# A change to a kernel

A Trainium2 kernel in raw Bass. Each change is traced through the code before it is run; then its result is given, and at the end why.

## The inputs

From the reference program:

~~~python
kernel_name = 'mk_perceiver_d1_seqx_r8_3b9205'
~~~

The reference program's inputs, by name, type and shape:

~~~text
x: float32 [32, 64, 512]
ctx_4096: float32 [32, 128, 512]
L0_xattn_Wq_d: float32 [512, 64]
L0_xattn_W_qk: float32 [64, 512]
L0_xattn_Wkv_d: float32 [512, 32]
L0_xattn_Wv_u: float32 [32, 512]
L0_attn_Wqkv: float32 [512, 384]
L0_attn_bqkv: float32 [384]
L0_attn_Wo: float32 [128, 512]
L0_attn_bo: float32 [512]
L0_ffn_weight: float32 [512, 512]
L0_ffn_hadamard: float32 [512, 512]
~~~

## The kernel

This version passes the check below.

~~~python
from contextlib import ExitStack
import numpy as np
import concourse.bass as bass
from concourse import mybir
F32 = mybir.dt.float32
BF16 = mybir.dt.bfloat16
ALU = mybir.AluOpType
ACT = mybir.ActivationFunctionType
AX = mybir.AxisListType
P = 128
B, SQ, SKV, E = 32, 64, 128, 512
PAIRS = B // 2
EC = E // P
NH, LAT = 16, 32
LQ = E // 8
D2 = E // 4
EPS = 1e-5
ROUND = 1.5 * 2.0 ** 23
QMAX, QMIN, FLOOR = 7.0, -8.0, 1e-5
def perceiver_kernel(nc, x_rows, x_cols, ctx_cols, wq_d, w_qk, wkv_d, wv_u, wqkv, bqkv, wo, bo, weight, hadamard, out):
    with ExitStack() as ctx:
        def sb(name, shape, dt=F32):
            return ctx.enter_context(nc.sbuf_tensor(name, shape, dt))
        def sem(name):
            return ctx.enter_context(nc.semaphore(name))
        wq_raw = sb("wq_raw", [P, EC, LQ])
        wq_c = sb("wq_c", [P, EC, LQ])
        wkv_s = sb("wkv_s", [P, EC, LAT])
        wqk2 = sb("wqk2", [P, E])
        wv_bd = sb("wv_bd", [P, EC, P])
        wqkv_s = sb("wqkv_s", [P, EC, 3 * D2])
        b_qkv = sb("b_qkv", [P, 3])
        wo_s = sb("wo_s", [P, E])
        bo_row = sb("bo_row", [P, E])
        bv_wide = sb("bv_wide", [P, P])
        const_row = sb("const_row", [P, E])
        had_s = sb("had_s", [P, EC, E])
        w_rows = sb("w_rows", [P, EC, E])
        w_neg = sb("w_neg", [P, E])
        tern = sb("tern", [P, EC, E], BF16)
        tern_t = sb("tern_t", [P, EC, E], BF16)
        w_abs = sb("w_abs", [P, EC])
        w_scale = sb("w_scale", [P, EC])
        w_half = sb("w_half", [P, EC])
        w_nhalf = sb("w_nhalf", [P, EC])
        w_wide = sb("w_wide", [P, EC, P])
        scale_row = sb("scale_row", [P, E])
        ident = sb("ident", [P, P])
        ident_b = sb("ident_b", [P, P], BF16)
        fold = sb("fold", [P, LAT])
        fold4 = sb("fold4", [P, 4, LAT])
        mean_w = sb("mean_w", [P, P])
        power = sb("power", [P, 1])
        score_scale = sb("score_scale", [P, 1])
        xt = sb("xt", [P, 2, EC, P])
        ct = sb("ct", [P, 2, EC, 2 * SKV])
        xr = sb("xr", [P, 2, E])
        stat1 = sb("stat1", [P, 6])
        mv1 = sb("mv1", [P, 2])
        var1 = sb("var1", [P, 1])
        rstd1 = sb("rstd1", [P, 1])
        rstd1_d = sb("rstd1_d", [P, 2])
        cq = sb("cq", [P, P])
        ckv_p = sb("ckv_p", [P, 2 * SKV])
        ckv_t = sb("ckv_t", [P, 2, SKV])
        q_t = sb("q_t", [P, 2, EC, SQ])
        ckv_n = sb("ckv_n", [P, 2, 2, LAT])
        mx = sb("mx", [P, 2, 8])
        prob = sb("prob", [P, 2, 8, SKV])
        prob_t = sb("prob_t", [P, 2, 8, P])
        sum_a = sb("sum_a", [P, 2, 8])
        rsum = sb("rsum", [P, EC, 4])
        u_t = sb("u_t", [P, EC, P])
        xm = sb("xm", [P, NH, LAT])
        x2 = sb("x2", [P, E])
        stat2 = sb("stat2", [P, 6])
        mv2 = sb("mv2", [P, 2])
        aux2 = sb("aux2", [P, 2])
        rstd2 = sb("rstd2", [P, 1])
        x2n = sb("x2n", [P, E])
        x2b = sb("x2b", [P, E])
        x2t = sb("x2t", [P, EC, P])
        q2 = sb("q2", [P, P])
        k2 = sb("k2", [P, P])
        v2 = sb("v2", [P, P])
        mx2 = sb("mx2", [P, 1])
        s2s = sb("s2s", [P, SQ])
        p2 = sb("p2", [P, P])
        sum2 = sb("sum2", [P, 1])
        rsum2 = sb("rsum2", [P, 1])
        p2t = sb("p2t", [P, P])
        o2t = sb("o2t", [P, P])
        x3 = sb("x3", [P, 2, E])
        stat3 = sb("stat3", [P, 6])
        mv3 = sb("mv3", [P, 2])
        aux3 = sb("aux3", [P, 2])
        rstd3 = sb("rstd3", [P, 1])
        x3n = sb("x3n", [P, E])
        x3t = sb("x3t", [P, EC, P])
        amax = sb("amax", [P, 1])
        qscale = sb("qscale", [P, 1])
        qinv = sb("qinv", [P, 1])
        z = sb("z", [P, E])
        qi = sb("qi", [P, E], BF16)
        qi_t = sb("qi_t", [P, EC, P], BF16)
        prod = sb("prod", [P, E])
        res = sb("res", [P, 2, E])
        ps = ctx.enter_context(nc.psum_tensor("ps", [P, 8, 512], F32))
        W0, W1, W2, W3 = 4, 5, 6, 7
        qit_bank = ps[:, W3, :].bitcast(BF16)[:, 0:E]
        ld_w = {k: sem("ld_" + k) for k in ("wq", "wkv", "wqk", "wv", "wqkv", "b", "wo", "w", "had")}
        ld_xt = [sem(f"ld_xt{i}") for i in range(2)]
        ld_ct = [sem(f"ld_ct{i}") for i in range(2)]
        ld_xr = [sem(f"ld_xr{i}") for i in range(2)]
        res_free = [sem(f"res_free{i}") for i in range(2)]
        (consts_set, ident_set, zero_wv, mean_made, wq_ready, wabs_done, wscale_done, whalf_done, neg_done,
         tern_done, ternt_made, ternt_read, fold_made, wide_done, row_made, row_read, cb_made, const_ready, bvw_done) = [sem(n) for n in (
            "consts_set", "ident_set", "zero_wv", "mean_made", "wq_ready", "wabs_done", "wscale_done", "whalf_done",
            "neg_done", "tern_done", "ternt_made", "ternt_read", "fold_made", "wide_done", "row_made", "row_read", "cb_made",
            "const_ready", "bvw_done")]
        names = ("cq", "ckvp", "ckvt", "qt", "ckvn", "s", "u", "xo", "x2t", "qkv", "s2", "p2t", "o2t", "wo", "x3t",
                 "had", "qit", "int")
        made = {k: sem("made_" + k) for k in names}
        read = {k: sem("read_" + k) for k in names}
        pt_made, pt_read = sem("pt_made"), [sem("pt_read_act"), sem("pt_read_dve")]
        done = {k: sem("done_" + k) for k in (
            "stat1", "mv1", "var1", "rstd1", "rstd1d", "mx", "exp", "rsum", "xm", "stat2", "mv2", "aux2", "rstd2", "x2n",
            "x2b", "mx2", "s2s", "exp2", "rsum2", "stat3", "mv3", "aux3", "rstd3", "x3n", "amax", "qscale", "qinv", "z",
            "qi", "res")}
        def after(eng, s, pair, per=1):
            if isinstance(pair, int) and pair < 0:
                return
            eng.wait_ge(s, (pair + 1) * per)
        def pipeline(eng, body):
            body(0, 0, 0, True, False, False, False)
            body(1, 0, 1, True, True, False, False)
            body(2, 1, 0, True, True, True, False)
            body(3, 1, 1, True, True, True, True)
            with eng.Fori(2, PAIRS // 2) as j:
                body(j * 2, j, 0, True, True, True, True)
                body(j * 2 + 1, j, 1, True, True, True, True)
            body(PAIRS, PAIRS // 2, 0, False, True, True, True)
            body(PAIRS + 1, PAIRS // 2, 1, False, False, True, True)
            body(PAIRS + 2, PAIRS // 2 + 1, 0, False, False, False, True)
        def pt_copy(eng, copy, a, g):
            eng.wait_ge(pt_made, a * 4 + g + 1)
            after(eng, made["u"], a - 1)
            return copy(prob_t[:, g // 2, 4 * (g % 2):4 * (g % 2) + 4, :],
                        ps[:, g, :].rearrange("p (i t) -> p i t", i=4))
        block = ctx.enter_context(nc.Block())
        @block.sync
        def _(sp):
            def load(pair, par):
                after(sp, made["cq"], pair - 2)
                sp.dma_start(xt[:, par], x_cols[bass.ds(pair, 1)].rearrange("o p c t -> (o p) c t")).then_inc(ld_xt[par], 16)
                after(sp, made["ckvp"], pair - 2)
                sp.dma_start(ct[:, par], ctx_cols[bass.ds(pair, 1)].rearrange("o p c t -> (o p) c t")).then_inc(ld_ct[par], 16)
                after(sp, read["xo"], pair - 2)
                sp.dma_start(xr[:, par], x_rows[bass.ds(pair, 1)].rearrange("o p e -> (o p) e")).then_inc(ld_xr[par], 16)
            def store(pair, par):
                after(sp, done["res"], pair)
                sp.dma_start(out[bass.ds(pair, 1)].rearrange("o p e -> (o p) e"), res[:, par]).then_inc(res_free[par], 16)
            sp.dma_start(wq_raw[:], wq_d.rearrange("(c p) n -> p c n", p=P)).then_inc(ld_w["wq"], 16)
            sp.dma_start(wkv_s[:], wkv_d.rearrange("(c p) n -> p c n", p=P)).then_inc(ld_w["wkv"], 16)
            load(0, 0)
            for r in range(2):
                sp.dma_start(wqk2[64 * r:64 * r + 64, :], w_qk).then_inc(ld_w["wqk"], 16)
            sp.dma_start(w_rows[:], weight.rearrange("(c p) n -> p c n", p=P)).then_inc(ld_w["w"], 16)
            load(1, 1)
            sp.wait_ge(zero_wv, 1)
            for r in range(4):
                sp.dma_start(wv_bd[32 * r:32 * r + 32, :, 32 * r:32 * r + 32],
                             wv_u.rearrange("l (c r d) -> l c r d", c=EC, r=4)[:, :, r, :]).then_inc(ld_w["wv"], 16)
            for s in range(3):
                sp.dma_start(b_qkv[:, s:s + 1], bqkv.rearrange("(s p o) -> s p o", p=P, o=1)[s]).then_inc(ld_w["b"], 16)
            sp.dma_start(bo_row[:], bo.rearrange("(o n) -> o n", o=1).to_broadcast([P, E])).then_inc(ld_w["b"], 16)
            sp.dma_start(wo_s[:], wo).then_inc(ld_w["wo"], 16)
            sp.dma_start(wqkv_s[:], wqkv.rearrange("(c p) n -> p c n", p=P)).then_inc(ld_w["wqkv"], 16)
            sp.dma_start(had_s[:], hadamard.rearrange("(c p) n -> p c n", p=P)).then_inc(ld_w["had"], 16)
            load(2, 0)
            load(3, 1)
            with sp.Fori(2, PAIRS // 2) as j:
                load(j * 2, 0)
                store(j * 2 - 4, 0)
                load(j * 2 + 1, 1)
                store(j * 2 - 3, 1)
            for p in range(PAIRS - 4, PAIRS):
                store(p, p % 2)
            for par in range(2):
                sp.wait_ge(res_free[par], 16 * (1 + PAIRS // 2))
        @block.gpsimd
        def _(pool):
            nc.gpsimd.memset(mean_w[:], 1.0 / E).then_inc(consts_set, 1)
            nc.gpsimd.memset(power[:], -0.5).then_inc(consts_set, 1)
            nc.gpsimd.memset(score_scale[:], float(LAT) ** -0.5).then_inc(consts_set, 1)
            nc.gpsimd.memset(ident[:], 0.0).then_inc(ident_set, 1)
            nc.gpsimd.memset(ident_b[:], 0.0).then_inc(ident_set, 1)
            nc.gpsimd.memset(p2[:], 0.0).then_inc(consts_set, 1)
            pool.wait_ge(ident_set, 2)
            for m in (ident, ident_b):
                nc.gpsimd.affine_select(out=m[:], in_=m[:], compare_op=ALU.not_equal, fill=1.0, base=0,
                                        pattern=[[-1, P]], channel_multiplier=1).then_inc(ident_set, 1)
            nc.gpsimd.memset(wv_bd[:], 0.0).then_inc(zero_wv, 1)
            pool.wait_ge(consts_set, 4)
            for par in range(2):
                nc.gpsimd.memset(res[:, par, 0:1], 0.0).then_inc(res_free[par], 16)
            def body(n, k, par, has_n, has_n1, has_n2, has_n3):
                n1, n2, n3 = n - 1, n - 2, n - 3
                if has_n2:
                    after(pool, done["aux3"], n2)
                    after(pool, made["x3t"], n2 - 1)
                    nc.gpsimd.tensor_tensor(rstd3[:], aux3[:, 0:1], power[:], ALU.pow).then_inc(done["rstd3"], 1)
                    pool.wait_ge(consts_set, 4)
                    after(pool, done["rstd3"], n2)
                    nc.gpsimd.tensor_scalar(x3n[:], x3[:, par], aux3[:, 1:2], rstd3[:], ALU.add, ALU.mult)\
                        .then_inc(done["x3n"], 1)
                if has_n:
                    after(pool, done["var1"], n)
                    after(pool, done["rstd1d"], n - 1)
                    nc.gpsimd.tensor_tensor(rstd1[:], var1[:], power[:], ALU.pow).then_inc(done["rstd1"], 1)
                    after(pool, done["rstd1"], n)
                    after(pool, done["exp"], n - 1, 2)
                    for bb in range(2):
                        for half in range(2):
                            rows = slice(64 * bb, 64 * bb + 64)
                            last = nc.gpsimd.tensor_tensor(rstd1_d[64 * half:64 * half + 64, bb:bb + 1],
                                                           rstd1[rows, :], score_scale[rows, :], ALU.mult)
                    last.then_inc(done["rstd1d"], 1)
                    after(pool, done["rstd1d"], n)
                if has_n3:
                    after(pool, read["int"], n3)
                    pool.wait_ge(res_free[1 - par], (k - 1 if par == 0 else k) * 16)
                    nc.gpsimd.tensor_tensor(res[:, 1 - par], prod[:], x3[:, 1 - par], ALU.add).then_inc(done["res"], 1)
                if has_n1:
                    after(pool, done["aux2"], n1)
                    after(pool, made["x2t"], n1 - 1)
                    nc.gpsimd.tensor_tensor(rstd2[:], aux2[:, 0:1], power[:], ALU.pow).then_inc(done["rstd2"], 1)
                    pool.wait_ge(consts_set, 4)
                    after(pool, done["rstd2"], n1)
                    nc.gpsimd.tensor_scalar(x2n[:], x2[:], aux2[:, 1:2], rstd2[:], ALU.add, ALU.mult)\
                        .then_inc(done["x2n"], 1)
                    if isinstance(n1, int) and n1 == 0:
                        pool.wait_ge(const_ready, 1)
                    after(pool, read["wo"], n1 - 1)
                    nc.gpsimd.tensor_tensor(x2b[:], x2[:], const_row[:], ALU.add).then_inc(done["x2b"], 1)
            pipeline(pool, body)
        @block.scalar
        def _(act):
            def copy(dst, src):
                return nc.scalar.activation(dst, src, ACT.Copy)
            def exp_a(n, bb):
                act.wait_ge(read["s"], n * 2 + 1 + bb)
                for i in range(8):
                    last = nc.scalar.activation(prob[:, bb, i], prob[:, bb, i], ACT.Exp, scale=rstd1_d[:, bb:bb + 1],
                                                accum_out=sum_a[:, bb, i:i + 1])
                last.then_inc(done["exp"], 1)
            def body(n, k, par, has_n, has_n1, has_n2, has_n3):
                n1, n2 = n - 1, n - 2
                if has_n:
                    after(act, made["cq"], n)
                    after(act, made["qt"], n - 1)
                    copy(cq[:], ps[:, W2, 0:P]).then_inc(read["cq"], 1)
                if has_n1:
                    pt_copy(act, copy, n1, 0).then_inc(pt_read[0], 1)
                if has_n2:
                    after(act, done["s2s"], n2)
                    after(act, made["p2t"], n2 - 1)
                    after(act, done["rsum2"], n2 - 1)
                    for bb in range(2):
                        h = slice(64 * bb, 64 * bb + 64)
                        last = nc.scalar.activation(p2[h, h], s2s[h, :], ACT.Exp, scale=float(D2) ** -0.5,
                                                    accum_out=sum2[h, :])
                        last.then_inc(done["exp2"], 1)
                if has_n:
                    after(act, made["ckvp"], n)
                    after(act, made["ckvt"], n - 1)
                    copy(ckv_p[:], ps[:, W0, 0:2 * SKV]).then_inc(read["ckvp"], 1)
                if has_n1:
                    pt_copy(act, copy, n1, 2).then_inc(pt_read[0], 1)
                if has_n2:
                    after(act, made["p2t"], n2)
                    after(act, made["o2t"], n2 - 1)
                    copy(p2t[:], ps[:, W1, 0:P]).then_inc(read["p2t"], 1)
                if has_n:
                    after(act, made["ckvt"], n)
                    after(act, made["s"], n - 1, 2)
                    copy(ckv_t[:], ps[:, W0, 0:2 * SKV].rearrange("p (b k) -> p b k", b=2)).then_inc(read["ckvt"], 1)
                    after(act, made["qt"], n)
                    copy(q_t[:], ps[:, W2, :].rearrange("p (c b q) -> p b c q", c=EC, b=2)).then_inc(read["qt"], 1)
                if has_n2:
                    after(act, made["o2t"], n2)
                    after(act, made["wo"], n2 - 1)
                    copy(o2t[:], ps[:, W1, 0:P]).then_inc(read["o2t"], 1)
                if has_n:
                    act.wait_ge(ld_w["b"], 64)
                    after(act, made["ckvn"], n)
                    after(act, made["u"], n - 2)
                    copy(ckv_n[:, par], ps[:, W0, 0:2 * LAT].rearrange("p (b l) -> p b l", b=2))\
                        .then_inc(read["ckvn"], 1)
                if has_n1:
                    after(act, made["u"], n1)
                    after(act, made["xo"], n1 - 1)
                    copy(u_t[:], ps[:, W0, :].rearrange("p (c t) -> p c t", c=EC)).then_inc(read["u"], 1)
                if has_n2:
                    after(act, made["x3t"], n2)
                    after(act, made["had"], n2 - 1)
                    copy(x3t[:], ps[:, W1, :].rearrange("p (c t) -> p c t", c=EC)).then_inc(read["x3t"], 1)
                if has_n1:
                    after(act, made["x2t"], n1)
                    after(act, made["qkv"], n1 - 1)
                    copy(x2t[:], ps[:, W2, :].rearrange("p (c t) -> p c t", c=EC)).then_inc(read["x2t"], 1)
                if has_n:
                    after(act, done["rstd1d"], n)
                    after(act, done["rsum"], n1)
                    exp_a(n, 0)
                if has_n1:
                    after(act, made["qkv"], n1)
                    after(act, made["s2"], n1 - 1)
                    after(act, made["o2t"], n1 - 1)
                    nc.scalar.activation(q2[:], ps[:, W0, 0:P], ACT.Identity, bias=b_qkv[:, 0:1])
                    nc.scalar.activation(k2[:], ps[:, W0, P:2 * P], ACT.Identity, bias=b_qkv[:, 1:2])
                    copy(v2[:], ps[:, W0, 2 * P:3 * P]).then_inc(read["qkv"], 1)
                if has_n:
                    exp_a(n, 1)
            pipeline(act, body)
        @block.vector
        def _(dve):
            V = nc.vector
            dve.wait_ge(mean_made, 1)
            V.tensor_tensor(wq_c[:], wq_raw[:], ps[:, W0, 0:LQ].unsqueeze(1).to_broadcast([P, EC, LQ]),
                            ALU.subtract).then_inc(wq_ready, 1)
            dve.wait_ge(ident_set, 4)
            V.tensor_reduce(fold[:], ident[:].rearrange("p (r l) -> p l r", r=4), AX.X, ALU.add).then_inc(fold_made, 1)
            dve.wait_ge(fold_made, 1)
            V.tensor_copy(fold4[:], fold[:].unsqueeze(1).to_broadcast([P, 4, LAT])).then_inc(fold_made, 1)
            def ternary_scales():
                dve.wait_ge(ld_w["w"], 16)
                V.tensor_reduce(w_abs[:], w_rows[:], AX.X, ALU.add, apply_absolute_value=True).then_inc(wabs_done, 1)
                dve.wait_ge(wabs_done, 1)
                V.tensor_scalar(w_scale[:], w_abs[:], 1.0 / E, FLOOR, ALU.mult, ALU.max).then_inc(wscale_done, 1)
                dve.wait_ge(wscale_done, 1)
                V.tensor_scalar(w_half[:], w_scale[:], 0.5, None, ALU.mult)
                V.tensor_scalar(w_nhalf[:], w_scale[:], -0.5, None, ALU.mult).then_inc(whalf_done, 1)
                V.tensor_copy(w_wide[:], w_scale[:].unsqueeze(2).to_broadcast([P, EC, P])).then_inc(wide_done, 1)
            def ternary_weights():
                dve.wait_ge(whalf_done, 1)
                for c in range(EC):
                    if c:
                        dve.wait_ge(tern_done, c)
                    V.tensor_scalar(w_neg[:], w_rows[:, c, :], w_nhalf[:, c:c + 1], None, ALU.is_lt)\
                        .then_inc(neg_done, 1)
                    dve.wait_ge(neg_done, c + 1)
                    V.scalar_tensor_tensor(tern[:, c, :], w_rows[:, c, :], w_half[:, c:c + 1], w_neg[:], ALU.is_gt,
                                           ALU.subtract).then_inc(tern_done, 1)
            def set_tern_t(half):
                dve.wait_ge(ternt_made, half + 1)
                V.tensor_copy(tern_t[:, 2 * half:2 * half + 2, :],
                              ps[:, W1 if half == 0 else W3, :].bitcast(BF16).rearrange("p (c o) -> p c o", c=2))\
                    .then_inc(ternt_read, 1)
            def stats(src, stat, mv, aux, key, pair):
                V.bn_stats(stat[:], src).then_inc(done["stat" + key], 1)
                dve.wait_ge(ld_w["w"], 16)
                after(dve, done["stat" + key], pair)
                V.bn_aggr(mv[:], stat[:]).then_inc(done["mv" + key], 1)
                after(dve, done["mv" + key], pair)
                after(dve, done["x" + key + "n"], pair - 1)
                V.tensor_scalar(aux[:, 1:2], mv[:, 0:1], -1.0, None, ALU.mult)
                V.tensor_scalar(aux[:, 0:1], mv[:, 1:2], EPS, None, ALU.add).then_inc(done["aux" + key], 1)
            def body(n, k, par, has_n, has_n1, has_n2, has_n3):
                n1, n2, n3 = n - 1, n - 2, n - 3
                if has_n3:
                    after(dve, made["had"], n3)
                    V.tensor_reduce(amax[:], ps[:, W3, :], AX.X, ALU.max, apply_absolute_value=True)\
                        .then_inc(done["amax"], 1)
                    after(dve, done["amax"], n3)
                    after(dve, read["int"], n3 - 1)
                    V.tensor_scalar(qscale[:], amax[:], FLOOR, 1.0 / QMAX, ALU.max, ALU.mult)\
                        .then_inc(done["qscale"], 1)
                    after(dve, done["qscale"], n3)
                    V.reciprocal(qinv[:], qscale[:]).then_inc(done["qinv"], 1)
                    after(dve, done["qinv"], n3)
                    V.tensor_scalar(z[:], ps[:, W3, :], qinv[:], ROUND, ALU.mult, ALU.add).then_inc(read["had"], 1)
                    after(dve, read["had"], n3)
                    after(dve, made["qit"], n3 - 1)
                    V.tensor_scalar(qi[:], z[:], ROUND, QMAX, ALU.subtract, ALU.min).then_inc(done["qi"], 1)
                if has_n2:
                    after(dve, made["s2"], n2)
                    V.tensor_reduce(mx2[:], ps[:, W1, 0:SQ], AX.X, ALU.max).then_inc(done["mx2"], 1)
                    after(dve, done["mx2"], n2)
                    after(dve, done["exp2"], n2 - 1, 2)
                    V.tensor_scalar(s2s[:], ps[:, W1, 0:SQ], mx2[:], None, ALU.subtract).then_inc(done["s2s"], 1)
                if has_n1:
                    pt_copy(dve, V.tensor_copy, n1, 1).then_inc(pt_read[1], 1)
                if has_n3:
                    after(dve, made["qit"], n3)
                    after(dve, made["int"], n3 - 1)
                    V.tensor_scalar(qi_t[:], qit_bank.rearrange("p (c t) -> p c t", c=EC), QMIN, None, ALU.max)\
                        .then_inc(read["qit"], 1)
                if has_n1:
                    pt_copy(dve, V.tensor_copy, n1, 3).then_inc(pt_read[1], 1)
                    after(dve, done["exp"], n1, 2)
                    after(dve, done["xm"], n1 - 1)
                    for bb in range(2):
                        for half in range(2):
                            last = V.reciprocal(
                                rsum[64 * bb:64 * bb + 64, half::2, :],
                                sum_a[64 * half:64 * half + 64, bb, :].rearrange("p (r c) -> p c r", r=4))
                    last.then_inc(done["rsum"], 1)
                if has_n2:
                    after(dve, done["exp2"], n2, 2)
                    after(dve, read["wo"], n2 - 1)
                    V.reciprocal(rsum2[:], sum2[:]).then_inc(done["rsum2"], 1)
                    after(dve, made["wo"], n2)
                    after(dve, done["rsum2"], n2)
                    after(dve, done["x2b"], n2)
                    after(dve, done["res"], n2 - 2)
                    V.scalar_tensor_tensor(x3[:, par], ps[:, W1, :], rsum2[:], x2b[:], ALU.mult, ALU.add)\
                        .then_inc(read["wo"], 1)
                if has_n2:
                    after(dve, read["wo"], n2)
                    stats(x3[:, par], stat3, mv3, aux3, "3", n2)
                if has_n:
                    after(dve, made["cq"], n)
                    dve.wait_ge(ld_xr[par], (k + 1) * 16)
                    V.bn_stats(stat1[:], xr[:, par]).then_inc(done["stat1"], 1)
                    dve.wait_ge(ld_w["wq"], 16)
                    after(dve, done["stat1"], n)
                    V.bn_aggr(mv1[:], stat1[:]).then_inc(done["mv1"], 1)
                    after(dve, done["mv1"], n)
                    after(dve, done["rstd1"], n - 1)
                    V.tensor_scalar(var1[:], mv1[:, 1:2], EPS, None, ALU.add).then_inc(done["var1"], 1)
                if has_n3:
                    after(dve, made["int"], n3)
                    after(dve, done["res"], n3 - 1)
                    V.scalar_tensor_tensor(prod[:], ps[:, W3, :], qscale[:], scale_row[:], ALU.mult, ALU.mult)\
                        .then_inc(read["int"], 1)
                if has_n1:
                    after(dve, made["xo"], n1)
                    after(dve, done["x2b"], n1 - 1)
                    V.tensor_tensor(xm[:], ps[:, W2, :].rearrange("p (h d) -> p h d", h=NH),
                                    rsum[:].rearrange("p c (r o) -> p (c r) o", o=1).to_broadcast([P, NH, LAT]), ALU.mult)\
                        .then_inc(done["xm"], 1)
                    after(dve, done["xm"], n1)
                    V.tensor_tensor(x2[:], xm[:].rearrange("p h d -> p (h d)"), xr[:, 1 - par], ALU.add)\
                        .then_inc(read["xo"], 1)
                    after(dve, read["xo"], n1)
                    stats(x2[:], stat2, mv2, aux2, "2", n1)
                if isinstance(n, int) and n == 1:
                    dve.wait_ge(cb_made, 1)
                    V.tensor_tensor(const_row[:], ps[:, W3, :], bo_row[:], ALU.add).then_inc(const_ready, 1)
                    set_tern_t(0)
                def less_max(bb):
                    s_b = ps[:, 0:4, 256 * bb:256 * bb + 256].rearrange("p r (h k) -> p r h k", h=2)
                    V.tensor_reduce(mx[:, bb].rearrange("p (r h) -> p r h", r=4), s_b, AX.X, ALU.max)\
                        .then_inc(done["mx"], 1)
                    if bb == 0:
                        after(dve, pt_made, n - 1, 4)
                    dve.wait_ge(done["mx"], n * 2 + 1 + bb)
                    V.tensor_tensor(prob[:, bb].rearrange("p (r h) k -> p r h k", r=4), s_b,
                                    mx[:, bb].rearrange("p (r h o) -> p r h o", r=4, o=1)
                                    .to_broadcast([P, 4, 2, SKV]), ALU.subtract).then_inc(read["s"], 1)
                if isinstance(n, int) and n == 0:
                    ternary_scales()
                if has_n:
                    after(dve, made["s"], n, 2)
                    less_max(0)
                    less_max(1)
                if isinstance(n, int) and n == 0:
                    ternary_weights()
                    dve.wait_ge(ld_w["b"], 64)
                    V.tensor_copy(bv_wide[:], b_qkv[:, 2:3].to_broadcast([P, P])).then_inc(bvw_done, 1)
                if isinstance(n, int) and n == 1:
                    set_tern_t(1)
                    dve.wait_ge(row_made, 1)
                    V.tensor_copy(scale_row[:], ps[:, W1, :]).then_inc(row_read, 1)
            pipeline(dve, body)
        @block.tensor
        def _(pe):
            pe.wait_ge(consts_set, 4)
            pe.wait_ge(ld_w["wq"], 16)
            for c in range(EC):
                mm = pe.matmul(ps[:, W0, 0:LQ], mean_w[:], wq_raw[:, c, :], start=(c == 0), stop=(c == EC - 1))
            mm.then_inc(mean_made, 1)
            pe.wait_ge(ident_set, 4)
            pe.wait_ge(wq_ready, 1)
            for key, count in (("wkv", 1), ("wqk", 2)):
                pe.wait_ge(ld_w[key], 16 * count)
            pe.wait_ge(fold_made, 2)
            def ternary_transposed(half):
                pe.wait_ge(tern_done, EC)
                bank = ps[:, W1 if half == 0 else W3, :].bitcast(BF16)
                for c in range(2):
                    for o in range(EC):
                        mm = pe.transpose(bank[:, (EC * c + o) * P:(EC * c + o + 1) * P],
                                          tern[:, o, (2 * half + c) * P:(2 * half + c + 1) * P], ident_b[:])
                mm.then_inc(ternt_made, 1)
            def wide_rows_first():
                pe.wait_ge(bvw_done, 1)
                pe.wait_ge(ld_w["wo"], 16)
                pe.matmul(ps[:, W3, :], bv_wide[:], wo_s[:], start=True, stop=True).then_inc(cb_made, 1)
                ternary_transposed(0)
            def wide_rows_second():
                pe.wait_ge(const_ready, 1)
                ternary_transposed(1)
                pe.wait_ge(wide_done, 1)
                pe.wait_ge(ternt_read, 1)
                for o in range(EC):
                    mm = pe.matmul(ps[:, W1, o * P:(o + 1) * P], w_wide[:, o, :], ident[:], start=True, stop=True)
                mm.then_inc(row_made, 1)
            def body(n, k, par, has_n, has_n1, has_n2, has_n3):
                n1, n2, n3 = n - 1, n - 2, n - 3
                def scores(bb, h):
                    for r in range(4):
                        g = slice(32 * r, 32 * r + 32)
                        mm = pe.matmul(ps[:, r, 256 * bb + P * h:256 * bb + P * h + P],
                                       q_t[g, bb, 2 * h:2 * h + 2, :].rearrange("p c q -> p (c q)"),
                                       ckv_t[g, bb, :], start=True, stop=True)
                    if h:
                        mm.then_inc(made["s"], 1)
                def had(ch):
                    mm = pe.matmul(ps[:, W3, :], x3t[:, ch, :], had_s[:, ch, :], start=(ch == 0), stop=(ch == EC - 1))
                    if ch == EC - 1:
                        mm.then_inc(made["had"], 1)
                def weighted(bb):
                    for r in range(4):
                        mm = pe.matmul(ps[32 * r:32 * r + 32, W0, :].rearrange("p (c t) -> p c t", c=EC)
                                       [:, :, 64 * bb:64 * bb + 64],
                                       ckv_n[:, 1 - par, bb, :],
                                       prob_t[:, bb, 2 * r:2 * r + 2, :].rearrange("p i (h q) -> p (i h) q", h=2),
                                       start=True, stop=True)
                    if bb:
                        mm.then_inc(made["u"], 1)
                def integers(ch):
                    mm = pe.matmul(ps[:, W3, :], qi_t[:, ch, :], tern_t[:, ch, :], start=(ch == 0), stop=(ch == EC - 1))
                    if ch == EC - 1:
                        mm.then_inc(made["int"], 1)
                def transposed(g):
                    if g % 2 == 0:
                        pe.wait_ge(done["exp"], n1 * 2 + g // 2 + 1)
                    for i in range(4):
                        mm = pe.transpose(ps[:, g, i * P:(i + 1) * P], prob[:, g // 2, 4 * (g % 2) + i, :], ident[:])
                    mm.then_inc(pt_made, 1)
                if has_n:
                    pe.wait_ge(ld_xt[par], (k + 1) * 16)
                    after(pe, read["x2t"], n2)
                    if isinstance(n, int) and n == 1:
                        after(pe, read["qt"], n1)
                    for i in range(2):
                        for t in range(2):
                            ch = 2 * t + i
                            mm = pe.matmul(ps[64 * t:64 * t + 64, W2, 0:P], wq_c[:, ch, :], xt[:, par, ch, :],
                                           start=(i == 0), stop=(i == 1))
                    mm.then_inc(made["cq"], 1)
                if has_n1:
                    after(pe, read["s"], n1, 2)
                    transposed(0)
                    transposed(1)
                if has_n2:
                    after(pe, read["qkv"], n2)
                    after(pe, read["x3t"], n3)
                    if isinstance(n, int) and n == 2:
                        pe.wait_ge(row_read, 1)
                    for bb in range(2):
                        h = slice(64 * bb, 64 * bb + 64)
                        mm = pe.matmul(ps[h, W1, 0:SQ], q2[:, h], k2[:, h], start=True, stop=True)
                    mm.then_inc(made["s2"], 1)
                if has_n:
                    pe.wait_ge(ld_ct[par], (k + 1) * 16)
                    after(pe, read["qkv"], n2)
                    if isinstance(n, int) and n == 1:
                        after(pe, read["ckvn"], n1)
                    for ch in range(EC):
                        mm = pe.matmul(ps[32 * ch:32 * ch + 32, W0, 0:2 * SKV], wkv_s[:, ch, :], ct[:, par, ch, :],
                                       start=True, stop=True)
                    mm.then_inc(made["ckvp"], 1)
                if has_n1:
                    transposed(2)
                    transposed(3)
                if has_n3:
                    after(pe, done["qi"], n3)
                    for ch in range(EC):
                        mm = pe.transpose(qit_bank[:, ch * P:(ch + 1) * P], qi[:, ch * P:(ch + 1) * P], ident_b[:])
                    mm.then_inc(made["qit"], 1)
                if has_n:
                    after(pe, read["cq"], n)
                    for ch in range(EC):
                        mm = pe.matmul(ps[:, W2, ch * P:(ch + 1) * P], wqk2[:, ch * P:(ch + 1) * P], cq[:],
                                       start=True, stop=True)
                    mm.then_inc(made["qt"], 1)
                if has_n2:
                    after(pe, done["exp2"], n2, 2)
                    pe.transpose(ps[:, W1, 0:P], p2[:], ident[:]).then_inc(made["p2t"], 1)
                if has_n:
                    after(pe, read["ckvp"], n)
                    pe.matmul(ps[:, W0, 0:2 * SKV], fold4[:].rearrange("p r l -> p (r l)"), ckv_p[:], start=True,
                              stop=True).then_inc(made["ckvt"], 1)
                if has_n3:
                    after(pe, read["qit"], n3)
                    integers(0)
                    integers(1)
                if has_n2:
                    after(pe, read["p2t"], n2)
                    pe.matmul(ps[:, W1, 0:P], v2[:], p2t[:], start=True, stop=True).then_inc(made["o2t"], 1)
                if has_n3:
                    integers(2)
                    integers(3)
                if has_n:
                    pe.wait_ge(ident_set, 4)
                    after(pe, read["ckvt"], n)
                    for bb in range(2):
                        mm = pe.transpose(ps[:, W0, bb * LAT:(bb + 1) * LAT], ckv_t[0:LAT, bb, :], ident[0:LAT, 0:LAT])
                    mm.then_inc(made["ckvn"], 1)
                if has_n2:
                    after(pe, read["o2t"], n2)
                    pe.matmul(ps[:, W1, :], o2t[:], wo_s[:], start=True, stop=True).then_inc(made["wo"], 1)
                if has_n1:
                    after(pe, read["ckvn"], n if has_n else n1)
                    for bb in range(2):
                        for i in range(2):
                            pe.wait_ge(pt_read[i], n1 * 2 + bb + 1)
                        weighted(bb)
                if has_n:
                    after(pe, read["qt"], n)
                    for i in range(2):
                        after(pe, pt_read[i], n1, 2)
                    scores(0, 0)
                if has_n1:
                    after(pe, read["u"], n1)
                    if has_n:
                        after(pe, read["qt"], n)
                    if isinstance(n, int) and n == 1:
                        pe.wait_ge(ld_w["wv"], 64)
                    for ch in range(EC):
                        mm = pe.matmul(ps[:, W2, ch * P:(ch + 1) * P], u_t[:, ch, :], wv_bd[:, ch, :], start=True,
                                       stop=True)
                    mm.then_inc(made["xo"], 1)
                if has_n:
                    scores(0, 1)
                    scores(1, 0)
                if isinstance(n, int) and n == 1:
                    wide_rows_first()
                if has_n2:
                    after(pe, done["x3n"], n2)
                    after(pe, read["wo"], n2)
                    for ch in range(EC):
                        mm = pe.transpose(ps[:, W1, ch * P:(ch + 1) * P], x3n[:, ch * P:(ch + 1) * P], ident[:])
                    mm.then_inc(made["x3t"], 1)
                if has_n:
                    scores(1, 1)
                if has_n2:
                    after(pe, read["x3t"], n2)
                    after(pe, read["int"], n3)
                    if isinstance(n, int) and n == 2:
                        pe.wait_ge(ternt_read, 2)
                        pe.wait_ge(ld_w["had"], 16)
                    had(0)
                    had(1)
                if has_n1:
                    after(pe, done["x2n"], n1)
                    after(pe, read["xo"], n1)
                    for ch in range(EC):
                        mm = pe.transpose(ps[:, W2, ch * P:(ch + 1) * P], x2n[:, ch * P:(ch + 1) * P], ident[:])
                    mm.then_inc(made["x2t"], 1)
                if isinstance(n, int) and n == 1:
                    wide_rows_second()
                if has_n2:
                    had(2)
                    had(3)
                if has_n1:
                    after(pe, read["x2t"], n1)
                    after(pe, read["u"], n1)
                    if isinstance(n, int) and n == 1:
                        pe.wait_ge(ld_w["wqkv"], 16)
                    for s in range(3):
                        for ch in range(EC):
                            w, xc = wqkv_s[:, ch, s * P:(s + 1) * P], x2t[:, ch, :]
                            mm = pe.matmul(ps[:, W0, s * P:(s + 1) * P], w if s < 2 else xc, xc if s < 2 else w,
                                           start=(ch == 0), stop=(ch == EC - 1))
                    mm.then_inc(made["qkv"], 1)
            pipeline(pe, body)
def kernel(x, ctx_4096, L0_xattn_Wq_d, L0_xattn_W_qk, L0_xattn_Wkv_d, L0_xattn_Wv_u, L0_attn_Wqkv, L0_attn_bqkv,
           L0_attn_Wo, L0_attn_bo, L0_ffn_weight, L0_ffn_hadamard):
    import concourse.bacc as bacc
    from concourse.bass_utils import run_bass_kernel_spmd
    x = np.asarray(x)
    cx = np.asarray(ctx_4096)
    x_rows = np.ascontiguousarray(x.reshape(PAIRS, P, E))
    x_cols = np.ascontiguousarray(x.reshape(PAIRS, P, EC, P).transpose(0, 3, 2, 1))
    ctx_cols = np.ascontiguousarray(cx.reshape(PAIRS, 2 * SKV, EC, P).transpose(0, 3, 2, 1))
    named = [("x_rows", x_rows), ("x_cols", x_cols), ("ctx_cols", ctx_cols), ("wq_d", L0_xattn_Wq_d),
             ("w_qk", L0_xattn_W_qk), ("wkv_d", L0_xattn_Wkv_d), ("wv_u", L0_xattn_Wv_u), ("wqkv", L0_attn_Wqkv),
             ("bqkv", L0_attn_bqkv), ("wo", L0_attn_Wo), ("bo", L0_attn_bo), ("weight", L0_ffn_weight),
             ("hadamard", L0_ffn_hadamard)]
    nc = bacc.Bacc("TRN2", target_bir_lowering=False, num_devices=1)
    arrays, args = {}, []
    for name, a in named:
        a = np.ascontiguousarray(a)
        arrays[name] = a
        args.append(nc.dram_tensor(name, a.shape, mybir.dt.from_np(a.dtype), kind="ExternalInput").ap())
    args.append(nc.dram_tensor("y", (PAIRS, P, E), F32, kind="ExternalOutput").ap())
    perceiver_kernel(nc, *args)
    r = run_bass_kernel_spmd(nc, [arrays], core_ids=[0])
    return r.results[0]["y"].reshape(B, SQ, E)
~~~

## The check

Each version is built for the chip and then run in the instruction-level simulator with its race detector on. The run must end, and the outputs must be finite and agree with the reference within bounds. A version can fail by a data race, a semaphore race, a deadlock, NaN or inf, wrong values, a read of memory that it has not written, or a refusal by the build. The simulator fills memory that was never written with NaN and refuses most reads of bytes that still belong to an earlier tile. The race detector takes semaphore waits and drains, with what follows from them, as order. Queue order serves between TensorE's matmuls and transposes, except in the row-tile case below; on another engine it does not order a compute instruction's write after an earlier compute instruction's read, whatever the distance. It also counts as data races, when nothing orders them, two engines on one PSUM bank and 32-partition quadrant, reads included; two matmuls from different row tiles of one tiling mode into one bank and quadrant; and two Pool instructions in which different Q7 cores both read or both write the same 16 partitions, the cores being counted from each operand's start partition. A wait on an engine's compute instruction covers its earlier compute instructions. Most reads of SBUF or PSUM bytes last written under another tensor's name are refused, padding included.

## Change 1, to the kernel above

~~~diff
--- before.py
+++ after.py
@@ -368,6 +368,17 @@
                 V.tensor_scalar(aux[:, 0:1], mv[:, 1:2], EPS, None, ALU.add).then_inc(done["aux" + key], 1)
             def body(n, k, par, has_n, has_n1, has_n2, has_n3):
                 n1, n2, n3 = n - 1, n - 2, n - 3
+                def less_max(bb):
+                    dve.wait_ge(made["s"], n * 2 + 1 + bb)
+                    s_b = ps[:, 0:4, 256 * bb:256 * bb + 256].rearrange("p r (h k) -> p r h k", h=2)
+                    V.tensor_reduce(mx[:, bb].rearrange("p (r h) -> p r h", r=4), s_b, AX.X, ALU.max)\
+                        .then_inc(done["mx"], 1)
+                    if bb == 0:
+                        after(dve, pt_made, n - 1, 4)
+                    dve.wait_ge(done["mx"], n * 2 + 1 + bb)
+                    V.tensor_tensor(prob[:, bb].rearrange("p (r h) k -> p r h k", r=4), s_b,
+                                    mx[:, bb].rearrange("p (r h o) -> p r h o", r=4, o=1)
+                                    .to_broadcast([P, 4, 2, SKV]), ALU.subtract).then_inc(read["s"], 1)
                 if has_n3:
                     after(dve, made["had"], n3)
                     V.tensor_reduce(amax[:], ps[:, W3, :], AX.X, ALU.max, apply_absolute_value=True)\
@@ -391,34 +402,6 @@
                     V.tensor_scalar(s2s[:], ps[:, W1, 0:SQ], mx2[:], None, ALU.subtract).then_inc(done["s2s"], 1)
                 if has_n1:
                     pt_copy(dve, V.tensor_copy, n1, 1).then_inc(pt_read[1], 1)
-                if has_n3:
-                    after(dve, made["qit"], n3)
-                    after(dve, made["int"], n3 - 1)
-                    V.tensor_scalar(qi_t[:], qit_bank.rearrange("p (c t) -> p c t", c=EC), QMIN, None, ALU.max)\
-                        .then_inc(read["qit"], 1)
-                if has_n1:
-                    pt_copy(dve, V.tensor_copy, n1, 3).then_inc(pt_read[1], 1)
-                    after(dve, done["exp"], n1, 2)
-                    after(dve, done["xm"], n1 - 1)
-                    for bb in range(2):
-                        for half in range(2):
-                            last = V.reciprocal(
-                                rsum[64 * bb:64 * bb + 64, half::2, :],
-                                sum_a[64 * half:64 * half + 64, bb, :].rearrange("p (r c) -> p c r", r=4))
-                    last.then_inc(done["rsum"], 1)
-                if has_n2:
-                    after(dve, done["exp2"], n2, 2)
-                    after(dve, read["wo"], n2 - 1)
-                    V.reciprocal(rsum2[:], sum2[:]).then_inc(done["rsum2"], 1)
-                    after(dve, made["wo"], n2)
-                    after(dve, done["rsum2"], n2)
-                    after(dve, done["x2b"], n2)
-                    after(dve, done["res"], n2 - 2)
-                    V.scalar_tensor_tensor(x3[:, par], ps[:, W1, :], rsum2[:], x2b[:], ALU.mult, ALU.add)\
-                        .then_inc(read["wo"], 1)
-                if has_n2:
-                    after(dve, read["wo"], n2)
-                    stats(x3[:, par], stat3, mv3, aux3, "3", n2)
                 if has_n:
                     after(dve, made["cq"], n)
                     dve.wait_ge(ld_xr[par], (k + 1) * 16)
@@ -430,10 +413,43 @@
                     after(dve, done["rstd1"], n - 1)
                     V.tensor_scalar(var1[:], mv1[:, 1:2], EPS, None, ALU.add).then_inc(done["var1"], 1)
                 if has_n3:
+                    after(dve, made["qit"], n3)
+                    after(dve, made["int"], n3 - 1)
+                    V.tensor_scalar(qi_t[:], qit_bank.rearrange("p (c t) -> p c t", c=EC), QMIN, None, ALU.max)\
+                        .then_inc(read["qit"], 1)
+                if has_n1:
+                    pt_copy(dve, V.tensor_copy, n1, 3).then_inc(pt_read[1], 1)
+                    after(dve, done["exp"], n1, 2)
+                    after(dve, done["xm"], n1 - 1)
+                    for bb in range(2):
+                        for half in range(2):
+                            last = V.reciprocal(
+                                rsum[64 * bb:64 * bb + 64, half::2, :],
+                                sum_a[64 * half:64 * half + 64, bb, :].rearrange("p (r c) -> p c r", r=4))
+                    last.then_inc(done["rsum"], 1)
+                if has_n2:
+                    after(dve, done["exp2"], n2, 2)
+                    after(dve, read["wo"], n2 - 1)
+                    V.reciprocal(rsum2[:], sum2[:]).then_inc(done["rsum2"], 1)
+                if has_n3:
                     after(dve, made["int"], n3)
                     after(dve, done["res"], n3 - 1)
                     V.scalar_tensor_tensor(prod[:], ps[:, W3, :], qscale[:], scale_row[:], ALU.mult, ALU.mult)\
                         .then_inc(read["int"], 1)
+                if has_n2:
+                    after(dve, made["wo"], n2)
+                    after(dve, done["rsum2"], n2)
+                    after(dve, done["x2b"], n2)
+                    after(dve, done["res"], n2 - 2)
+                    V.scalar_tensor_tensor(x3[:, par], ps[:, W1, :], rsum2[:], x2b[:], ALU.mult, ALU.add)\
+                        .then_inc(read["wo"], 1)
+                if has_n2:
+                    after(dve, read["wo"], n2)
+                    stats(x3[:, par], stat3, mv3, aux3, "3", n2)
+                if isinstance(n, int) and n == 0:
+                    ternary_scales()
+                if has_n:
+                    less_max(0)
                 if has_n1:
                     after(dve, made["xo"], n1)
                     after(dve, done["x2b"], n1 - 1)
@@ -449,21 +465,7 @@
                     dve.wait_ge(cb_made, 1)
                     V.tensor_tensor(const_row[:], ps[:, W3, :], bo_row[:], ALU.add).then_inc(const_ready, 1)
                     set_tern_t(0)
-                def less_max(bb):
-                    s_b = ps[:, 0:4, 256 * bb:256 * bb + 256].rearrange("p r (h k) -> p r h k", h=2)
-                    V.tensor_reduce(mx[:, bb].rearrange("p (r h) -> p r h", r=4), s_b, AX.X, ALU.max)\
-                        .then_inc(done["mx"], 1)
-                    if bb == 0:
-                        after(dve, pt_made, n - 1, 4)
-                    dve.wait_ge(done["mx"], n * 2 + 1 + bb)
-                    V.tensor_tensor(prob[:, bb].rearrange("p (r h) k -> p r h k", r=4), s_b,
-                                    mx[:, bb].rearrange("p (r h o) -> p r h o", r=4, o=1)
-                                    .to_broadcast([P, 4, 2, SKV]), ALU.subtract).then_inc(read["s"], 1)
-                if isinstance(n, int) and n == 0:
-                    ternary_scales()
-                if has_n:
-                    after(dve, made["s"], n, 2)
-                    less_max(0)
+                if has_n:
                     less_max(1)
                 if isinstance(n, int) and n == 0:
                     ternary_weights()
@@ -624,6 +626,7 @@
                     for i in range(2):
                         after(pe, pt_read[i], n1, 2)
                     scores(0, 0)
+                    scores(0, 1)
                 if has_n1:
                     after(pe, read["u"], n1)
                     if has_n:
@@ -635,7 +638,6 @@
                                        stop=True)
                     mm.then_inc(made["xo"], 1)
                 if has_n:
-                    scores(0, 1)
                     scores(1, 0)
                 if isinstance(n, int) and n == 1:
                     wide_rows_first()
~~~

### Trace

1. Hunks.
- DVE: `less_max` is defined earlier and gains `dve.wait_ge(made["s"], n * 2 + 1 + bb)`. It reads `ps[:, 0:4, 256*bb:256*bb+256]` (banks 0–3) and writes `mx` and `prob`.
- DVE: the `qi_t`, `pt_copy` 3, `rsum`, `rsum2`, `x3` and stats-3 blocks move below the `stat1`/`var1` block.
- DVE: `prod` moves ahead of `x3`; `ternary_scales()` and `less_max(0)` move ahead of the `xm` block.
- DVE: `after(dve, made["s"], n, 2)` is removed; `less_max(1)` stays at the end.
- PE: `scores(0, 1)` moves up behind `scores(0, 0)`, ahead of the `xo` matmuls.

2. Counts on `made["s"]`. `scores` increments only `if h`, so `scores(0, 1)` gives 2n+1 and `scores(1, 1)` gives 2n+2.
- Old wait: (n+1)·2, both halves finished before any `less_max` read of banks 0–3.
- New wait: bb=0 needs 1 at n=0, 3 at n=1, 31 at n=15; bb=1 needs 2, 4, 32.
- The data each call reads is written by then, since matmuls complete in program order. The read-after-write closes on the new wait line.

3. Do the two halves share banks? `scores(bb, h)` writes `ps[:, r, 256 * bb + P * h : +P]` for r = 0..3. The stationary operand `q_t[g, bb, 2h:2h+2, :]` has 128 columns, so the output covers 128 partitions.
- bb=0 uses columns 0–255 of banks 0–3; bb=1 uses columns 256–511 of the same banks.
- `less_max(0)` reads columns 0–255 on all 128 partitions, twice: the reduce and the subtract.
- Same banks, all four quadrants, disjoint columns. The Trainium skill, PSUM — Partial Sum Buffer, states that a different address in the same bank and quadrant still collides, and the check counts it as a data race.

4. Trip n=0 (`has_n` only). PE order after `after(pe, read["qt"], n)`:
- `after(pe, pt_read[i], -1, 2)` returns at once.
- `scores(0, 0)`, `scores(0, 1)` (made["s"] = 1), then `scores(1, 0)` and `scores(1, 1)` with no wait between, because the `xo`, `wide_rows_first` and `x3t` blocks are skipped.
- DVE runs the stat1 block, `ternary_scales()`, then `less_max(0)`, whose first wait is made["s"] ≥ 1.

Does an earlier DVE wait already cover `scores(1, 0)`? The earlier waits are `mean_made`, `ident_set`, `fold_made`, `made["cq"]`, `ld_xr`, `ld_w` and DVE's own semaphores. None follows from `scores(1, 0)`.

Does PE hold back? PE's only wait on `read["s"]` is `after(pe, read["s"], n1, 2)` in body n+1, which comes after these matmuls. Nothing orders the reduce on banks 0–3 against the writes of `scores(1, 0)` and `scores(1, 1)`.

5. Trip n=5. Between `scores(0, 1)` and `scores(1, 0)` PE waits on `read["u"]` and `read["qt"]`, both ScalarE increments that do not follow `less_max(0)` of body 5. DVE's last wait on PE before that call is `made["wo"]`, issued ahead of the scores. So `scores(1, 0)` conflicts again.
- `scores(1, 1)` follows `done["x3n"]` and `read["wo"]` for pair 3, both produced ahead of `less_max(0)`, so it is unordered too.
- n=15 has the same shape.

6. Can the earlier `less_max(0)` deadlock? It needs `scores(0, 1)`. PE's DVE-side waits up to there are `done["qi"]`, `read["qit"]`, `pt_read[1]` and `done["exp2"]` through `done["s2s"]`, all earlier on DVE in the new order. `less_max(0)` also needs `pt_made` ≥ 4n, from the transposes earlier in the same PE body. No cycle forms.

7. Moved `stat1` block. It waits on `made["cq"]`, the first PE step, on `ld_xr`, and on `done["rstd1"]` of n−1 from Pool's previous body. `load` waits on `read["xo"]` of pair−2, produced in DVE body n−1. All are satisfiable.

8. Moved `prod`. `made["int"]` comes from `integers(3)`, which precedes the `wo` matmul on PE. `done["res"]` for n3−1 comes from Pool body n−1. The `x3` write needs `done["res"]` for n2−2 = n−4, the same increment. `had(0)` still waits on `read["int"]`, which closes W3.

9. `prob` and `mx` overwrites. `prob[:, 0]` is rewritten after `after(dve, pt_made, n - 1, 4)`, as before. `mx` is rewritten after `made["s"]`, which follows PE's wait on `read["s"]` of the previous pair.

10. Weighing. Counts, values and liveness hold. The one fault is the removed `after(dve, made["s"], n, 2)`: VectorE reads of banks 0–3 are unordered with TensorE writes to the other columns of those banks. No semaphore chain exists on any schedule, and the pair first arises at n=0. The forecast is a data race, a PSUM bank conflict between `less_max(0)` and `scores(1, 0)`.

Verdict before the run: it fails with a data race (chance of passing: 4 in 100).

### Result

The version failed with a data race.

~~~text
PsumBankConflict: PSUM bank conflict (core 0): DVE READ(ps) and the earlier PE WRITE(ps) both use PSUM bank 0, partitions 0-31, and nothing orders them: the earlier instruction is PE instruction #32 and engine DVE is only synchronized with PE instructions through #27.
Prior Instruction I-1418 :  PE Matmult out=[dt.float32@ps_set+384:[[4096, 128], [1, 128]]] in=[dt.float32@ckv_t_set+128:[[256, 32], [1, 128]], dt.float32@q_t_set+384:[[512, 32], [1, 128]]] start_tensor_calc=True stop_tensor_calc=True tile_size=(32, 128) tile_position=(0, 0) 
Current Instruction I-813 : DVE TensorReduce wait:S[made_s]>=1 out=[dt.float32@mx_set:[[16, 128], [1, 8]]] in=[dt.float32@ps_set:[[4096, 128], [512, 4], [128, 2], [1, 128]]] op=AluOpType.max axis=AxisListType.X  update:S[done_mx]++1
~~~

## Trying a fix

Steps 3, 4 and 10 already found this: DVE `TensorReduce` with S[made_s]>=1 is `less_max(0)`, and PE #32 at `ps_set+384` (256 + 128) is `scores(1, 1)`, covered only through PE #27. PE needs a wait on `read["s"]` ahead of `scores(1, 0)`, which covers both later calls.

~~~diff
--- before.py
+++ after.py
@@ -639,4 +639,5 @@
                     mm.then_inc(made["xo"], 1)
                 if has_n:
+                    pe.wait_ge(read["s"], n * 2 + 1)
                     scores(1, 0)
                 if isinstance(n, int) and n == 1:
~~~

The subtract of `less_max(0)` brings `read["s"]` to 2n+1 after both of its reads, so all second-half writes follow them, and the split waits stay. The new risk is a cycle: PE now waits for `less_max(0)` inside the body. `less_max(0)` needs `scores(0, 1)` and blocks fed by earlier PE work, while `xo` is issued before the wait, so none appears. The later increment to 2n+2 follows the wait. A hidden second conflict remains possible. Chance of passing: 91 in 100.

The patched version passed the check.

The run confirms that `pe.wait_ge(read["s"], n * 2 + 1)` ends the conflict without a deadlock in the simulator; the patched version was not run on a chip. It cures the fault and keeps the per-half waits and the early `less_max(0)`. It gives up the overlap of that call with the second-half scores and what TensorE queues behind them. A wait in `less_max(0)` for 2n+2 would also order the pair, but would give up its early start.

## Why change 1 failed

The rule that decides the case comes from the message and from the Trainium skill, PSUM — Partial Sum Buffer: two engines on one bank and quadrant collide even at disjoint columns.

Before the change, `after(dve, made["s"], n, 2)` held both `less_max` calls until the end of `scores(1, 1)`.

On a chip (not run), overlapping accesses would by that page raise `PSUM_COLLISION`, and the reduce would mostly read wrong data.

The trace in hindsight. Steps 3 and 4 decided it, and they hold.

Step 5 says `done["x3n"]` and `read["wo"]` are "both produced ahead of `less_max(0)`". Only `read["wo"]` is; `done["x3n"]` is a Pool increment that follows `done["aux3"]` and is unordered with `less_max(0)`. The conclusion stands.

Step 10 forecasts the pair with `scores(1, 0)`; the message names `scores(1, 1)`, which step 4 also listed. Both are unordered.

The patched version keeps the early `less_max(0)` and the moved `stat1` and `prod` blocks, and its pass supports steps 6, 7 and 8 in the simulator. Step 6's list of PE's DVE-side waits leaves out `after(pe, read["s"], n1, 2)` and, at n=2, `pe.wait_ge(row_read, 1)`; both increments come from the previous DVE body, so they form no cycle.

To carry over. When a wait on a group of matmuls is split so that VectorE or ScalarE reads the first part early, check whether the remaining matmuls write the same PSUM bank and quadrant; disjoint columns do not separate them.
